# A change to a kernel

A Trainium2 kernel in raw Bass. Each change is traced through the code before it is run; then its result is given, and at the end why.

## The inputs

From the reference program:

~~~python
kernel_name = 'mk_recurrent_d2_jaxref_r8_4ff155'
~~~

The reference program's inputs, by name, type and shape:

~~~text
L0_attn_x: float32 [1, 1024, 256]
L0_attn_Wq: float32 [256, 512]
L0_attn_Wk: float32 [256, 128]
L0_attn_Wv: float32 [256, 128]
L0_attn_Wo: float32 [512, 256]
L0_attn_lambda_q1: float32 [16]
L0_attn_lambda_k1: float32 [16]
L0_attn_lambda_q2: float32 [16]
L0_attn_lambda_k2: float32 [16]
L0_attn_gn_w: float32 [512]
L0_attn_gn_b: float32 [512]
L0_ffn_weight: float32 [256, 256]
L0_ffn_bias: float32 [256]
L1_attn_Wq: float32 [256, 256]
L1_attn_Wk: float32 [256, 256]
L1_attn_Wv: float32 [256, 256]
L1_attn_Wo: float32 [256, 256]
L1_attn_bo: float32 [256]
L1_ffn_gate_w: float32 [16, 256]
L1_ffn_W1: float32 [16, 176, 256]
L1_ffn_W2: float32 [16, 256, 176]
L1_ffn_W3: float32 [16, 176, 256]
L1_ffn_Ws1: float32 [352, 256]
L1_ffn_Ws2: float32 [256, 352]
L1_ffn_Ws3: float32 [352, 256]
~~~

## The kernel

This version passes the check below. Parts that the changes do not touch are left out, as marked.

~~~python
from contextlib import ExitStack
import concourse.bass as bass
from concourse import mybir
from concourse.alu_op_type import AluOpType as ALU
ACT = mybir.ActivationFunctionType
F32 = mybir.dt.float32
BF16 = mybir.dt.bfloat16
F32R = mybir.dt.float32r
I32 = mybir.dt.int32
AX = mybir.AxisListType
P = 128
ROOM = 212800
T = 1024
NT = T // P
D = 256
KD = D // P
NC = T // 512
DH = 16
EPS = 1e-5
PARTS = 96
STACK = PARTS + 3
PAIR = 24
LEAD = 38
LAM0 = 0.2
E, I = 16, 176
SH = 2 * I
NI = E * I + SH
GI = -(-NI // P)
QPARTS = (0, 1, 2, 0, 1, 0)
KPARTS = (0, 0, 0, 1, 1, 2)
def score_blocks():
    out = []
    for c in range(NC):
        for j in range(4 * c + 4):
            q0 = max(512 * c, P * j)
            for m in range(2):
                out.append((c, j, m, q0, 512 * (c + 1) - q0))
    return out
def max_blocks():
    out = []
    for i in range(NT):
        for m in range(2):
            for c in range(1 + i // 4):
                out.append((i, m, c, min(512, P * (i + 1) - 512 * c)))
    return out
SB = score_blocks()
MB = max_blocks()
assert len(SB) == PAIR and len(MB) == PAIR
def program(nc, x, wq, wk, wv, wo, lams, gnw, gnb, fw, fb, wq1, wk1, wv1, wo1, bo, gate,
            w1, w3, w2, onehot, unit, ident, swap, late, sels, rope, out):
    ctx = ExitStack()
    KEEP, TOP = 34976 // 4, 76288 // 4
    MID = ROOM // 4 - KEEP - TOP
    keep_t = ctx.enter_context(nc.sbuf_tensor("keep", [P, KEEP], F32))
    top_t = ctx.enter_context(nc.sbuf_tensor("top", [P, TOP], F32))
    mid_c = ctx.enter_context(ExitStack())
    mid_t = mid_c.enter_context(nc.sbuf_tensor("mid", [P, MID], F32))
    keep, mid = [keep_t, 0, KEEP, False], [mid_t, 0, MID, False]
    tmp, high = [top_t, 0, TOP, False], [top_t, TOP, 0, True]
    def sb(name, shape, dt, at=tmp):
        size = 1
        for n in shape[1:]:
            size *= n
        w = -(-size * (2 if dt == BF16 else 4) // 32) * 8
        if at[3]:
            at[1] -= w
        first = at[1]
        if not at[3]:
            at[1] += w
        assert (tmp[1] <= high[1] if at[0] is top_t else at[1] <= at[2]), (name, tmp[1], high[1], at[1], at[2])
        v = at[0][0:shape[0], first:first + w]
        v = (v.bitcast(BF16) if dt == BF16 else v)[:, 0:size]
        if len(shape) == 2:
            return v
        dims = "abcd"[0:len(shape) - 1]
        return v.rearrange(f"p ({' '.join(dims)}) -> p {' '.join(dims)}", **dict(zip(dims, shape[1:])))
    def sem(name, c=ctx):
        return c.enter_context(nc.semaphore(name))
    def linker(eng, s):
        n = [0]
        def link(ins):
            n[0] += 1
            ins.then_inc(s, 1)
            eng.wait_ge(s, n[0])
        return link
    with ctx:
        ps = ctx.enter_context(nc.psum_tensor("ps", [P, 8, 512], F32))
        psb = ps[:, :, :].bitcast(BF16)
        scr = nc.dram_tensor("part_scratch", [3, 5 * P, T], BF16, kind="Internal").ap()
        scr1 = nc.dram_tensor("part_scratch1", [3, 4 * P, T], BF16, kind="Internal").ap()
        xs = sb("xs", [P, NT, D], F32, keep)
        xn = sb("xn", [P, NT, D], F32, high)
        xT = sb("xT", [P, KD, T], F32, keep)
        g2 = sb("g2", [P, NT, D], F32, high)
        oh = sb("oh", [P, NT, 16, 32], F32, keep)
        idf = sb("idf", [P, P], F32, keep)
        idb = sb("idb", [P, P], BF16, keep)
        mkb = sb("mkb", [P, P], BF16, keep)
        sel = sb("sel", [P, 2, 66], F32, keep)
        lamv = sb("lamv", [P, 2], F32, keep)
        mv = sb("mv", [P, NT, 2], F32, keep)
        st6 = sb("st6", [P, NT, 6], F32, keep)
        rst = sb("rst", [P, NT], F32, keep)
        ve = sb("ve", [P, NT], F32, keep)
        mhalf = sb("mhalf", [P, NT], F32, keep)
        wo_s = sb("wo_s", [P, 4, D], F32, high)
        gn_s = sb("gn_s", [P, 2, 512], F32, high)
        spl = sb("spl", [P, 4, 3, 512], BF16, high)
        r1 = sb("r1", [P, 2, 512], F32, high)
        st16 = sb("st16", [P, 16, 6], F32, high)
        def combT(c):
            return oh[0:51, c, 8:16, :].rearrange("p h d -> p (h d)").bitcast(BF16)
        v0 = sb("v0", [P, 4, NT, 64], F32, mid)
        stack0 = sb("stack0", [P, 40, T], BF16, mid)
        ws = sb("ws", [P, 2, D], F32, mid)
        dqa = sb("dqa", [P, NT, D], BF16, mid)
        dqw = sb("dqw", [P, 2, D], BF16, mid)
        stk0 = [sem(f"stk0_{f}") for f in range(5)]
        stk1 = [sem(f"stk1_{f}") for f in range(4)]
        scr_ok = [sem(f"scr0_{n}") for n in range(4)]
        scr1_ok = [sem(f"scr1_{n}") for n in range(4)]
        UN = [(f, c) for f in (4, 0, 1, 2, 3) for c in range(NC)]
        UN1 = [(f, c) for f in (2, 0, 3, 1) for c in range(NC)]
        def stacked0(sp, u):
            f = UN[u][0]
            for v in (u - 1, u):
                sp.wait_ge(scr_ok[v % 4], 16 * (v // 4 + 1))
            base = 32 if f == 4 else 8 * f
            for n, j in enumerate(KPARTS if f == 4 else QPARTS):
                sp.dma_start(stack0[16 * n:16 * n + 16, base:base + 8, :],
                             scr[j, f * P:(f + 1) * P, :].rearrange("(m r) t -> r m t", r=16)).then_inc(stk0[f], 16)
        with ExitStack() as a:
            wq_s = sb("wq_s", [P, KD, 512], F32)
            swp = sb("swp", [P, P], F32)
            wk_s = sb("wk_s", [P, KD, P], F32)
            qs = sb("qs", [P, 2, 512], F32)
            wv_s = sb("wv_s", [P, KD, P], F32)
            rp = sb("rp", [P, 2, T], F32)
            tA = sb("tA", [P, 2, 512], F32)
            tB = sb("tB", [P, 2, 512], F32)
            mkf = tA[:, 0, 0:P]
            qf = sb("qf", [P, 2, 512], F32)
            lm = sb("lm", [P, 4, DH], F32)
            lp = sb("lp", [P, 2, DH], F32)
            ls = sb("ls", [P, 2], F32)
            le = sb("le", [P, 2], F32)
            ld_x, ld_w, ld_c, ld_f, ld_r = (sem(n, a) for n in ("ld_x", "ld_w", "ld_c", "ld_f", "ld_r"))
            stats, rstd, normed, ids = (sem(n, a) for n in ("stats", "rstd", "normed", "ids"))
            x_tr, xT_ok, proj, roped, added = (sem(n, a) for n in ("x_tr", "xT_ok", "proj", "roped", "added"))
            q_mm, qs_ok = sem("q_mm", a), sem("qs_ok", a)
            hi_ok, r1_ok, mid_ok, lo_ok = (
                sem(n, a) for n in ("hi_ok", "r1_ok", "mid_ok", "lo_ok"))
            v_mm, v_ok, v_clr = (sem(n, a) for n in ("v_mm", "v_ok", "v_clr"))
            lsum, lexp, dch, pch = (sem(n, a) for n in ("lsum", "lexp", "dch", "pch"))
            with nc.Block() as block:
                @block.sync
                def _(sp):
                    sp.dma_start(xs[:, :, :], x.rearrange("(t p) d -> p t d", p=P)).then_inc(ld_x, 16)
                    sp.dma_start(idf[:, :], ident).then_inc(ld_c, 16)
                    sp.dma_start(swp[:, :], swap).then_inc(ld_c, 16)
                    sp.dma_start(mkf, late).then_inc(ld_c, 16)
                    for t, w in ((wk_s, wk), (wv_s, wv), (wq_s, wq)):
                        sp.dma_start(t[:, :, :], w.rearrange("(c p) n -> p c n", p=P)).then_inc(ld_w, 16)
                    sp.dma_start(rp[:, :, :], rope.rearrange("m p t -> p m t")).then_inc(ld_r, 16)
                    sp.dma_start(ws[:, :, :], fw.rearrange("(c p) n -> p c n", p=P)).then_inc(ld_f, 16)
                    for n in range(4):
                        sp.dma_start(lm[:, n, :], lams[n].partition_broadcast(P)).then_inc(ld_f, 16)
                    sp.dma_start(gn_s[:, 0, :], gnw.partition_broadcast(P)).then_inc(ld_f, 16)
                    sp.dma_start(gn_s[:, 1, :], gnb.partition_broadcast(P)).then_inc(ld_f, 16)
                    sp.dma_start(wo_s[:, :, :], wo.rearrange("(c p) n -> p c n", p=P)).then_inc(ld_f, 16)
                    sp.dma_start(sel[:, :, :], sels.rearrange("m p k -> p m k")).then_inc(ld_f, 16)
                    sp.dma_start(stack0[PARTS:STACK, 32:40, :], unit[:, 0:8, :]).then_inc(stk0[4], 16)
                    for u, (f, c) in enumerate(UN):
                        sp.wait_ge(lo_ok, u + 1)
                        sp.dma_start(scr[:, f * P:(f + 1) * P, c * 512:(c + 1) * 512].rearrange("j p t -> p j t"),
                                     spl[:, u % 4, :, :]).then_inc(scr_ok[u % 4], 16)
                        if u in (3, 5):
                            stacked0(sp, u - 2)
                    sp.wait_ge(ld_f, 16 * 9)
                @block.gpsimd
                def _(pool):
                    link = linker(pool, pch)
                    link(nc.gpsimd.memset(v0[:, :, :, :], 0.0))
                    nc.gpsimd.memset(v0[:, :, :, 32:33], 1.0).then_inc(v_clr, 1)
                    nc.gpsimd.memset(mhalf[:, :], -0.5)
                    pool.wait_ge(stats, NT)
                    link(nc.gpsimd.tensor_scalar(ve[:, :], mv[:, :, 1], EPS, None, ALU.add))
                    nc.gpsimd.tensor_tensor(rst[:, :], ve[:, :], mhalf[:, :], ALU.pow).then_inc(rstd, 1)
                    for u in range(len(UN) + 2):
                        if u < len(UN):
                            pool.wait_ge(roped, u + 1)
                            if u >= 2:
                                pool.wait_ge(r1_ok, u - 1)
                            nc.gpsimd.tensor_tensor(qf[:, u % 2, :], tA[:, u % 2, :], tB[:, u % 2, :],
                                                    ALU.add).then_inc(added, 1)
                        if u >= 2:
                            pool.wait_ge(mid_ok, u - 1)
# ... lines 198 to 206 left out
                    def plain(u):
                        act.wait_ge(q_mm, u + 1)
                        if u >= 2:
                            act.wait_ge(proj, u - 1)
                        nc.scalar.copy(qs[:, u % 2, :], ps[:, 2 * (u % 3), :]).then_inc(qs_ok, 1)
                    plain(0)
                    for u in range(len(UN) + 1):
                        if u + 1 < len(UN):
                            plain(u + 1)
                        if u < len(UN):
                            act.wait_ge(added, u + 1)
                            if u >= 4:
                                act.wait_ge(scr_ok[u % 4], 16 * (u // 4))
                            nc.scalar.copy(spl[:, u % 4, 0, :], qf[:, u % 2, :]).then_inc(hi_ok, 1)
                        if u >= 1:
                            act.wait_ge(r1_ok, u)
                            nc.scalar.copy(spl[:, (u - 1) % 4, 1, :], r1[:, (u - 1) % 2, :]).then_inc(mid_ok, 1)
                    for n in range(2):
                        act.wait_ge(v_mm, n + 1)
                        nc.scalar.copy(v0[:, :, 4 * n:4 * n + 4, 0:32].rearrange("p k t d -> p t k d"),
                                       ps[:, 6 + n, :].rearrange("p (t k d) -> p t k d", t=4, k=4)).then_inc(v_ok, 1)
                    act.wait_ge(lsum, 1)
                    nc.scalar.activation(le[:, :], ls[:, :], ACT.Exp).then_inc(lexp, 1)
                @block.vector
                def _(dve):
                    link = linker(dve, dch)
                    dve.wait_ge(ld_c, 48)
                    nc.vector.tensor_copy(idb[:, :], idf[:, :]).then_inc(ids, 1)
                    nc.vector.tensor_copy(mkb[:, :], mkf)
                    dve.wait_ge(ld_x, 16)
                    for t in range(NT):
                        last = nc.vector.bn_stats(st6[:, t, :], xs[:, t, :])
                    link(last)
                    for t in range(NT):
                        nc.vector.bn_aggr(mv[:, t, :], st6[:, t, :]).then_inc(stats, 1)
                    dve.wait_ge(stats, NT)
                    dve.wait_ge(rstd, 1)
                    for t in range(NT):
                        nc.vector.tensor_scalar(xn[:, t, :], xs[:, t, :], mv[:, t, 0:1], rst[:, t:t + 1],
                                                ALU.subtract, ALU.mult).then_inc(normed, 1)
                    dve.wait_ge(ld_r, 16)
                    dve.wait_ge(ld_f, 16 * 9)
                    for n in range(2):
                        last = nc.vector.tensor_tensor(lp[:, n, :], lm[:, 2 * n, :], lm[:, 2 * n + 1, :], ALU.mult)
                    link(last)
                    nc.vector.tensor_reduce(ls[:, :], lp[:, :, :], AX.X, ALU.add).then_inc(lsum, 1)
                    nc.vector.memset(lamv[:, 0:1], 1.0)
                    for u in range(len(UN) + 1):
                        if u < len(UN):
                            f, c = UN[u]
                            dve.wait_ge(proj, u + 1)
                            if u >= 2:
                                dve.wait_ge(added, u - 1)
                            b = 2 * (u % 3)
                            nc.vector.tensor_tensor(tA[:, u % 2, :], ps[:, b, :], rp[:, 0, c * 512:(c + 1) * 512],
                                                    ALU.mult)
                            nc.vector.tensor_tensor(tB[:, u % 2, :], ps[:, b + 1, :],
# ... lines 264 to 271 left out
                    link(nc.vector.tensor_tensor(lamv[:, 1:2], le[:, 1:2], le[:, 0:1], ALU.subtract))
                    nc.vector.tensor_scalar(lamv[:, 1:2], lamv[:, 1:2], -LAM0, None, ALU.add)
                @block.tensor
                def _(pe):
# ... lines 276 to 284 left out
                    def swapped(u):
                        pe.wait_ge(qs_ok, u + 1)
                        nc.tensor.matmul(ps[:, 2 * (u % 3) + 1, :], swp[:, :], qs[:, u % 2, :], start=True,
                                         stop=True).then_inc(proj, 1)
                    for u, (f, c) in enumerate(UN):
                        if u < 3:
                            pe.wait_ge(xT_ok, 4 if u == 2 else 2 * (c + 1))
                        else:
                            pe.wait_ge(roped, u - 2)
                        w, o = (wk_s, 0) if f == 4 else (wq_s, f * P)
                        for k in range(KD):
                            last = nc.tensor.matmul(ps[:, 2 * (u % 3), :], w[:, k, o:o + P],
# ... lines 297 to 308 left out
        def attention(layer, stack, vall, N, loaded, late):
            first = layer == 0
            here = tmp if first else mid
            dv = 33 if first else 17
            ow = 32 if first else 16
            with ExitStack() as b:
                pr = sb(f"pr{layer}", [P, 4, 512], F32, here)
                osb = sb(f"osb{layer}", [P, 2, 512], F32, here)
                nm = sb(f"nm{layer}", [P, 2, 2, NT], F32, here)
                mx = sb(f"mx{layer}", [P, 2, 4, 2], F32, here)
                mr = sb(f"mr{layer}", [P, 2, 2 * NT], F32, here)
                mt = sb(f"mt{layer}", [P, P], BF16, here)
                zero = sb(f"zero{layer}", [P, 2 * NT], F32, here)
                mrow = sb(f"mrow{layer}", [48, P], BF16, here)
                def part(j):
                    return mt[:, 16 * j:16 * j + 16]
# ... lines 325 to 327 left out
                if first:
                    am, pw, iv = (sb(n, [P, 8], F32) for n in ("am", "pw", "iv"))
                    qa, qb = (sb(n, [P, D], F32) for n in ("qa", "qb"))
                    quant = sem("quant", b)
                tm = sb(f"tm{layer}", [P, 2, 4, 2, 32], F32, here) if first else None
                def s(name):
                    return sem(f"{name}{layer}", b)
                s_ready, s_maxed, st_ready, p_ready, multiplied = s("s_ready"), s("s_maxed"), s("st_ready"), s("p_ready"), s("multiplied")
                o_evac, sel_done, t_free = s("o_evac"), s("sel_done"), s("t_free")
                nm_ready, mt_ready, mt_T, mrow_ready, landed = s("nm_ready"), s("mt_ready"), s("mt_T"), s("mrow_ready"), s("landed")
                cleared, masked = s("cleared"), s("masked")
                inverted, weighed, halves, summed, pch = s("inverted"), s("weighed"), s("halves"), s("summed"), s("pch")
                BLOCKS = N * PAIR
                S_RING, AHEAD = 3, 2
                S_BANK, ST_BANK, ACC, TB = 0, S_RING, 5, 7
                MT_STEP = PAIR - 1 - LEAD % PAIR + 4
                SEL1, SEL0 = 7, 11
                QOPS = 11
                assert SEL0 < MT_STEP < PAIR < LEAD
                def out_number(n):
                    pair, k = divmod(n, PAIR)
                    return {SEL1: 2 * pair - 1, SEL0: 2 * pair}.get(k, -1)
                def queries(pair, m):
                    return stack[:, 2 * pair + m, :]
                def keys(pair, m):
                    return stack[:, (32 + 2 * (pair // 4) if first else 2 * N + 2 * pair) + m, :]
                def s_bank(n):
                    return S_BANK + n % (S_RING + AHEAD if n < PAIR else S_RING)
                def on_diagonal(n):
                    c, j, _, _, _ = SB[n % PAIR]
                    return j >= 4 * c
                def parts(c):
                    return tb[:, c, 0:8 * dv].rearrange("p (i m d) -> p i m d", i=4, m=2)
                with nc.Block() as block:
                    @block.tensor
                    def _(pe):
                        def max_step(n):
                            pair = n // PAIR
                            i, m, c, w = MB[n % PAIR]
                            if n % PAIR == 0:
                                loaded(pe, pair)
                            ring = S_RING + AHEAD if n < PAIR else S_RING
                            if n >= ring:
                                pe.wait_ge(s_maxed, n - ring + 1)
                            bank = ps[:, s_bank(n), :]
                            diag = c == i // 4
                            ins = nc.tensor.matmul(bank[:, 0:w], queries(pair, m)[0:PARTS, i * P:(i + 1) * P],
                                                   keys(pair, m)[0:PARTS, c * 512:c * 512 + w],
                                                   start=True, stop=not diag)
                            if diag:
                                ins = nc.tensor.matmul(bank[:, w - P:w], idb[:, :], mkb[:, :], start=False, stop=True)
                            ins.then_inc(s_ready, 1)
                        def score_step(n):
                            pair = n // PAIR
                            c, j, m, q0, w = SB[n % PAIR]
                            if n % PAIR == 0:
                                pe.wait_ge(landed, 48 * (pair + 1))
                            nc.tensor.matmul(ps[:, ST_BANK + n % AHEAD, 0:w],
                                             keys(pair, m)[0:STACK, j * P:(j + 1) * P],
                                             queries(pair, m)[0:STACK, q0:q0 + w],
                                             start=True, stop=True).then_inc(st_ready, 1)
                        def value_step(n):
                            pair = n // PAIR
                            c, j, m, q0, w = SB[n % PAIR]
                            if on_diagonal(n):
                                pe.wait_ge(masked, sum(map(on_diagonal, range(n + 1))))
                            if n % PAIR in (0, 8) and pair > 0:
                                pe.wait_ge(o_evac, 2 * (pair - 1) + c + 1)
                            if first:
                                r0, rw, v = 64 * m, 64, vall[:, pair // 4, j, :]
                                start, stop = j == 0, j == 4 * c + 3
                            else:
                                r0, rw, v = 32 * (m + 2 * c * (j % 2)), 32, vall[:, 2 * pair + m, j, :]
                                start, stop = j <= c, j >= 4 * c + 3 - c
                            nc.tensor.matmul(ps[r0:r0 + rw, ACC + c, q0 - 512 * c:512], v, pr[:, n % 4, 0:w],
                                             start=start, stop=stop).then_inc(multiplied, 1)
                        def maxima(pair, outputs):
                            pe.wait_ge(mt_ready, pair + 1)
                            if pair > 0:
                                pe.wait_ge(mrow_ready, pair)
                                pe.wait_ge(t_free, outputs)
                            nc.tensor.transpose(psb[:, TB, 0:P], mt[:, :], idb[:, :]).then_inc(mt_T, 1)
                        def sel_step(o, moved):
                            c = o % 2
                            pe.wait_ge(o_evac, o + 1)
                            pe.wait_ge(mrow_ready, moved)
                            if o > 0:
                                pe.wait_ge(t_free, o)
                            rows = P if first or c == 1 else 64
                            for i in range(4):
                                ins = nc.tensor.matmul(ps[:, TB, i * 2 * dv:(i + 1) * 2 * dv],
                                                       osb[0:rows, c, i * P:(i + 1) * P],
                                                       sel[0:rows, layer, 0:2 * dv], start=True, stop=True)
                            ins.then_inc(sel_done, 1)
                        for n in range(LEAD):
                            max_step(n)
# ... lines 424 to 443 left out
                    def _(act):
                        def exps(n):
                            w = SB[n % PAIR][4]
                            act.wait_ge(st_ready, n + 1)
                            if n >= 4:
                                act.wait_ge(multiplied, n - 3)
                            nc.scalar.activation(pr[:, n % 4, 0:w], ps[:, ST_BANK + n % AHEAD, 0:w], ACT.Exp,
                                                 scale=0.25).then_inc(p_ready, 1)
                        def evac(pair, c):
                            act.wait_ge(multiplied, PAIR * pair + (8 if c == 0 else PAIR))
                            if pair > 0:
                                act.wait_ge(sel_done, 2 * pair + c - 1)
                            rows = P if first or c == 1 else 64
                            nc.scalar.copy(osb[0:rows, c, :], ps[0:rows, ACC + c, :]).then_inc(o_evac, 1)
                        def outputs(o):
                            act.wait_ge(sel_done, o + 1)
                            if o >= 2:
                                act.wait_ge(summed, o - 1)
                            nc.scalar.copy(tb[:, o % 2, 0:8 * dv], ps[:, TB, 0:8 * dv]).then_inc(t_free, 1)
                        for n in range(AHEAD):
                            exps(n)
                        for n in range(BLOCKS):
                            if n + AHEAD < BLOCKS:
                                exps(n + AHEAD)
                            if n % PAIR == 8:
                                evac(n // PAIR, 0)
                            if n % PAIR == 0 and n > 0:
                                evac(n // PAIR - 1, 1)
                            if out_number(n) >= 0:
                                outputs(out_number(n))
                        evac(N - 1, 1)
                        outputs(2 * N - 1)
                    @block.vector
                    def _(dve):
                        def max_step(n):
                            pair, k = divmod(n, PAIR)
                            i, m, c, w = MB[k]
                            if k == 0 and pair >= 2:
                                dve.wait_ge(mt_ready, pair - 1)
                            dve.wait_ge(s_ready, n + 1)
                            bank = ps[:, s_bank(n), 0:w]
                            if i < 4:
                                ins = nc.vector.tensor_reduce(nm[:, pair % 2, m, i:i + 1], bank, AX.X, ALU.max,
                                                              negate=True)
                            else:
                                ins = nc.vector.tensor_reduce(mx[:, m, i - 4, c:c + 1], bank, AX.X, ALU.max)
                            ins.then_inc(s_maxed, 1)
                            if k == PAIR - 1:
                                dve.wait_ge(s_maxed, n + 1)
                                nc.vector.tensor_reduce(nm[:, pair % 2, :, 4:8], mx[:, :, :, :], AX.X, ALU.max,
                                                        negate=True).then_inc(nm_ready, 1)
                        def maxima(pair):
                            dve.wait_ge(mt_T, pair + 1)
                            if pair > 0:
                                dve.wait_ge(landed, 48 * pair)
                            nc.vector.tensor_copy(mrow[:, :], psb[0:48, TB, 0:P]).then_inc(mrow_ready, 1)
                        def invert(o):
                            dve.wait_ge(t_free, o + 1)
                            if o > 0:
                                dve.wait_ge(summed, o)
                            nc.vector.reciprocal(rs[:, :, :], parts(o % 2)[:, :, :, dv - 1]).then_inc(inverted, 1)
                        def head_stats(pair):
                            dve.wait_ge(summed, 2 * pair + 2)
                            nc.vector.bn_stats(st16[:, pair, :], oh[:, :, pair, :])
                        def mxfp4(piece, j):
                            t = piece - 2 if piece >= 2 else piece
                            src, dst = (xn, dqa) if piece >= 2 else (ws, dqw)
                            s3, d3, a3 = (v.rearrange("p (b e) -> p b e", e=32)
                                          for v in (src[:, t, :], dst[:, t, :], qa[:, :]))
                            wide = [P, 8, 32]
                            if j > 0 or piece > 0:
                                dve.wait_ge(quant, QOPS * piece + j)
                            if j == 0:
                                ins = nc.vector.tensor_reduce(am[:, :], s3, AX.X, ALU.max, apply_absolute_value=True)
                            if j == 1:
                                ins = nc.vector.tensor_scalar(am[:, :], am[:, :], 1.1754943508222875e-38, None, ALU.max)
                            if j == 2:
                                ins = nc.vector.tensor_scalar(pw[:, :].bitcast(I32), am[:, :].bitcast(I32), 0x7F800000,
                                                              None, ALU.bitwise_and)
                            if j == 3:
                                ins = nc.vector.tensor_scalar(iv[:, :].bitcast(I32), pw[:, :].bitcast(I32), -1.0,
                                                              float(254 << 23), ALU.mult, ALU.add)
                            if j == 4:
                                ins = nc.vector.scalar_tensor_tensor(a3, s3, 4.0, iv[:, :].unsqueeze(2).to_broadcast(wide),
                                                                     ALU.mult, ALU.mult)
                            if j == 5:
                                ins = nc.vector.tensor_scalar(qa[:, :], qa[:, :], 6.0, -6.0, ALU.min, ALU.max)
                            if j == 6:
                                ins = nc.vector.tensor_scalar(qb[:, :].bitcast(I32), qa[:, :].bitcast(I32), 0x7F800000,
                                                              None, ALU.bitwise_and)
                            if j == 7:
                                ins = nc.vector.tensor_scalar(qb[:, :], qb[:, :], 1.0, 0.75 * 2 ** 23, ALU.max, ALU.mult)
                            if j in (8, 9):
                                ins = nc.vector.tensor_tensor(qa[:, :], qa[:, :], qb[:, :],
                                                              ALU.add if j == 8 else ALU.subtract)
                            if j == 10:
                                ins = nc.vector.scalar_tensor_tensor(d3, a3, 0.25, pw[:, :].unsqueeze(2).to_broadcast(wide),
                                                                     ALU.mult, ALU.mult)
                            ins.then_inc(quant, 1)
                        for n in range(LEAD):
                            max_step(n)
# ... lines 545 to 562 left out
                    def _(pool):
# ... lines 564 to 566 left out
                        def split(pair):
                            pool.wait_ge(nm_ready, pair + 1)
                            if pair > 0:
                                pool.wait_ge(mt_T, pair)
                            a = nm[:, pair % 2, :, :].rearrange("p m i -> p (m i)")
                            nc.gpsimd.tensor_tensor(part(0), a, zero[:, :], ALU.add).then_inc(pch, 1)
                            pool.wait_ge(pch, 3 * pair + 1)
                            nc.gpsimd.tensor_tensor(mr[:, 0, :], a, part(0), ALU.subtract).then_inc(pch, 1)
                            pool.wait_ge(pch, 3 * pair + 2)
                            nc.gpsimd.tensor_tensor(part(1), mr[:, 0, :], zero[:, :], ALU.add).then_inc(pch, 1)
                            pool.wait_ge(pch, 3 * pair + 3)
                            nc.gpsimd.tensor_tensor(part(2), mr[:, 0, :], part(1), ALU.subtract).then_inc(mt_ready, 1)
                        def normalise(o):
# ... lines 580 to 588 left out
                            for m in range(2):
                                to = tm[:, c, :, m, :] if first else oh[:, 4 * c:4 * c + 4, pair, m * 16:m * 16 + 16]
                                ins = nc.gpsimd.tensor_tensor(to, parts(c)[:, :, m, 0:ow],
                                                              r[:, :, m].unsqueeze(2).to_broadcast([P, 4, ow]), ALU.mult)
                            if first:
                                ins.then_inc(halves, 1)
                                pool.wait_ge(halves, o + 1)
                                ins = nc.gpsimd.tensor_tensor(oh[:, 4 * c:4 * c + 4, pair, :], tm[:, c, :, 0, :],
                                                              tm[:, c, :, 1, :], ALU.add)
                            ins.then_inc(summed, 1)
                        def mask(n):
                            pool.wait_ge(p_ready, n + 1)
                            square = pr[:, n % 4, 0:P]
                            nc.gpsimd.affine_select(out=square, in_=square, pattern=[[1, P]], compare_op=ALU.is_ge,
                                                    fill=0.0, base=0, channel_multiplier=-1).then_inc(masked, 1)
# ... lines 604 to 613 left out
                    def _(sp):
                        def rows(pair):
                            sp.wait_ge(mrow_ready, pair + 1)
                            for j in range(3):
                                sp.dma_start(stack[PARTS + j:PARTS + j + 1, 2 * pair:2 * pair + 2, :]
                                             .rearrange("o m t -> o (m t)"),
                                             mrow[16 * j:16 * j + 16, :]).then_inc(landed, 16)
                        def weights(pair):
                            lo, hi = pair * NI // N, (pair + 1) * NI // N
                            for n, w in ((0, w1), (1, w3)):
                                sp.dma_start(w13[:, n, :, lo:hi], w[:, lo:hi].rearrange("(c p) n -> p c n", p=P)
                                             ).then_inc(ld_m, 16)
                            lo, hi = pair * (GI - 1) // N, (pair + 1) * (GI - 1) // N
                            sp.dma_start(w2s[:, lo:hi, :], w2[lo * P:hi * P, :].rearrange("(c p) n -> p c n", p=P)
                                         ).then_inc(ld_m, 16)
                        for pair in range(N):
                            rows(pair)
                            late(sp, pair)
                            if not first:
                                weights(pair)
                        if not first:
                            sp.dma_start(w2s[0:NI - (GI - 1) * P, GI - 1, :], w2[(GI - 1) * P:NI, :]).then_inc(ld_m, 16)
                        sp.wait_ge(landed, 48 * N)
        tmp[1] = 0
        def loaded0(pe, pair):
            if pair == 0:
                pe.wait_ge(stk0[4], 16 * 7)
            if pair % 4 == 0:
                pe.wait_ge(stk0[pair // 4], 16 * 6)
        def late0(sp, pair):
            if pair < 3:
                stacked0(sp, 5 + 2 * pair)
# ... lines 646 to 649 left out
        def stacked1(sp, u):
            f = UN1[u][0]
            for v in (u - 1, u):
                sp.wait_ge(scr1_ok[v % 4], 16 * (v // 4 + 1))
            for n, j in enumerate(QPARTS if f < 2 else KPARTS):
                sp.dma_start(stack1[16 * n:16 * n + 16, 8 * f:8 * f + 8, :],
                             scr1[j, f * P:(f + 1) * P, :].rearrange("(m r) t -> r m t", r=16)).then_inc(stk1[f], 16)
        middle(nc, locals())
        tmp[1], high[1] = 0, TOP
        w13 = sb("w13", [P, 2, KD, NI], F32, high)
        w2s = sb("w2s", [P, GI, D], F32, high)
        ld_m = sem("ld_m")
        def loaded1(pe, pair):
            if pair % 4 == 0:
                pe.wait_ge(stk1[2 + pair // 4], 16 * (6 if pair else 7))
                pe.wait_ge(stk1[pair // 4], 16 * 6)
        def late1(sp, pair):
            if pair < 2:
                stacked1(sp, 5 + 2 * pair)
# ... lines 669 to 671 left out
def middle(nc, env):
    ps, psb, xs, xn, xT, g2, oh = (env[n] for n in ("ps", "psb", "xs", "xn", "xT", "g2", "oh"))
    idf, mv, st6, rst, ve, mhalf, wo_s, gn_s = (
        env[n] for n in ("idf", "mv", "st6", "rst", "ve", "mhalf", "wo_s", "gn_s"))
    v1, spl, r1, stack1, scr1, idb, combT = (
        env[n] for n in ("v1", "spl", "r1", "stack1", "scr1", "idb", "combT"))
    st16, dqa, dqw, stk1 = (env[n] for n in ("st16", "dqa", "dqw", "stk1"))
    sb, sem, linker = env["sb"], env["sem"], env["linker"]
    with ExitStack() as a:
# ... lines 681 to 696 left out
        row = sb("row", [1, P], F32)
# ... lines 698 to 709 left out
        with nc.Block() as block:
# ... lines 711 to 725 left out
            def _(pool):
# ... lines 727 to 735 left out
                for t in range(NT):
                    pool.wait_ge(stats2, t + 1)
                    link(nc.gpsimd.tensor_scalar(ve[:, t:t + 1], mv[:, t, 1:2], EPS, None, ALU.add))
                    nc.gpsimd.tensor_tensor(rst[:, t:t + 1], ve[:, t:t + 1], mhalf[:, t:t + 1],
                                            ALU.pow).then_inc(rstd2, 1)
# ... lines 741 to 751 left out
                def transposed(t):
                    act.wait_ge(y_tr, t + 1)
                    if t >= 2:
                        act.wait_ge(s_ok, t - 1)
                    nc.scalar.mul(yT[:, t % 2, :], ps[:, t % 2, :], 1.0 - LAM0).then_inc(yT_ok, 1)
# ... lines 757 to 760 left out
                def value(t):
                    act.wait_ge(v_mm, t + 1)
                    nc.scalar.copy(v1[:, :, t, 0:16], ps[:, 6 + t % 2, 0:D].rearrange("p (h d) -> p h d", h=16)
                                   ).then_inc(v_ok, 1)
# ... lines 765 to 792 left out
            def norm2(dve, t):
                dve.wait_ge(stats2, t + 1)
                dve.wait_ge(rstd2, t + 1)
                nc.vector.tensor_scalar(xn[:, t, :], xs[:, t, :], mv[:, t, 0:1], rst[:, t:t + 1],
                                        ALU.subtract, ALU.mult).then_inc(xn_ok, 1)
            @block.vector
            def _(dve):
                link = linker(dve, dch)
                def ot(t):
                    return oh[:, t, :, :].rearrange("p h d -> p (h d)")
# ... lines 803 to 811 left out
                link(nc.vector.tensor_tensor(pm[:, :], pm[:, :], pm[:, :], ALU.mult))
                nc.vector.tensor_tensor(pq[:, :], pq[:, :], pm[:, :], ALU.add).then_inc(stats, 1)
                dve.wait_ge(tot, 2)
                nc.vector.tensor_scalar(var[:, :], ps[:, 7, 16:32], EPS, None, ALU.add).then_inc(stats, 1)
                dve.wait_ge(rstd, 1)
                def heads(v):
                    return v.rearrange("p (h d) -> p h d", h=16)
                def wide(v):
                    return v.unsqueeze(2).to_broadcast([P, 16, 32])
# ... lines 821 to 823 left out
                def gn(t):
                    if t >= 2:
                        dve.wait_ge(y_tr, t - 1)
                    b = y[:, t % 2, :]
                    link(nc.vector.tensor_tensor(b, ot(t), gn_s[:, 0, :], ALU.mult))
                    nc.vector.tensor_tensor(b, b, gn_s[:, 1, :], ALU.add).then_inc(y_ok, 1)
                gn(0)
                gn(1)
                for t in range(NT):
                    dve.wait_ge(f_th, 2 * (t // 2) + 2)
                    nc.vector.scalar_tensor_tensor(g2[:, t, :], g2[:, t, :], 1.0,
                                                   ps[:, 3 + t // 2, (t % 2) * D:(t % 2 + 1) * D],
                                                   ALU.add, ALU.mult).then_inc(g2_ok, 1)
                dve.wait_ge(g2_ok, NT)
                for t in range(NT):
# ... lines 839 to 843 left out
                    link(nc.vector.scalar_tensor_tensor(u2[:, t % 2, :], g2[:, t, :], 0.5, ps[:, 2 + t % 2, 0:D],
                                                        ALU.mult, ALU.mult))
                    nc.vector.tensor_tensor(xs[:, t, :], xs[:, t, :], u2[:, t % 2, :], ALU.add).then_inc(x_ok, 1)
                    dve.wait_ge(x_ok, t + 1)
                    link(nc.vector.bn_stats(st6[:, t, :], xs[:, t, :]))
# ... lines 849 to 851 left out
                def each(instruction):
                    for t in range(NT):
                        ins = instruction(t)
                    link(ins)
# ... lines 856 to 897 left out
            def _(pe):
                def tr(t):
                    pe.wait_ge(y_ok, t + 1)
                    if t >= 2:
                        pe.wait_ge(yT_ok, t - 1)
                    for k in range(4):
                        last = nc.tensor.transpose(ps[:, t % 2, k * P:(k + 1) * P], y[:, t % 2, k * P:(k + 1) * P],
                                                   idf[:, :])
                    last.then_inc(y_tr, 1)
# ... lines 907 to 916 left out
                for n, part in enumerate((pm, pq)):
                    pe.wait_ge(stats, n + 1)
                    nc.tensor.matmul(ps[:, 7, 16 * n:16 * n + 16], share[:, :], part[:, :], start=True,
                                     stop=True).then_inc(tot, 1)
                def values(t):
                    pe.wait_ge(ldw, 64)
# ... lines 923 to 935 left out
                for t in range(NT):
                    z = ps[:, 3 + t // 2, (t % 2) * D:(t % 2 + 1) * D]
                    for k in range(KD):
                        nc.tensor.matmul(z, aT[:, k, t * P:(t + 1) * P], wT[:, k, :], start=k == 0, stop=False)
                    nc.tensor.matmul(z, row[:, :], bia[:, :], start=False, stop=True).then_inc(f_mm, 1)
                tr(0)
                tr(1)
# ... lines 943 to 979 left out
def experts(nc, env):
    ps, xs, xT, oh, idf, combT = (env[n] for n in ("ps", "xs", "xT", "oh", "idf", "combT"))
    w13, w2s, ld_m, out = (env[n] for n in ("w13", "w2s", "ld_m", "out"))
    sb, sem = env["sb"], env["sem"]
    LAST = GI - 1
    UNITS = NC * GI
    PASSES = ((0, 0), (0, 1), (1, 0))
    def rows(i):
        return NI - LAST * P if isinstance(i, int) and i == LAST else P
    with ExitStack() as a:
        def new(name, shape, dt):
            return a.enter_context(nc.sbuf_tensor(name, shape, dt))
# ... lines 992 to 1013 left out
        def sweep(eng_fori, step):
            for c in range(NC):
                for i in range(4):
                    step(c, i, i)
                with eng_fori(2, 11) as g2:
                    for u in range(2):
                        step(c, u, 2 * g2 + u)
                for i in range(22, GI):
                    step(c, i, i)
        def slot(c, k):
            return (c * GI + k) % 2
        with nc.Block() as block:
            @block.sync
            def _(sp):
                sp.dma_start(wo1[:, :, :], env["wo1"].rearrange("(c p) n -> p c n", p=P)).then_inc(ld, 16)
                sp.dma_start(bo[:, :], env["bo"].partition_broadcast(P)).then_inc(ld, 16)
                sp.dma_start(ones[:, :], env["onehot"]).then_inc(ld, 16)
                for t in range(NT):
                    sp.wait_ge(fo_ok, t + 1)
                    sp.dma_start(out[t * P:(t + 1) * P, :], gg[:, t, :]).then_inc(stored, 16)
                sp.wait_ge(stored, 16 * NT)
            @block.tensor
            def _(pe):
# ... lines 1037 to 1053 left out
                def hidden(c, k, i):
# ... lines 1055 to 1070 left out
                    nc.tensor.matmul(ps[0:r, CB + b, :], ones[:, bass.ds(i * P, r)], combT(c),
                                     start=True, stop=True).then_inc(c_ok, 1)
                def down(c, k, i):
                    n, b, r = c * GI + i, slot(c, k), rows(i)
# ... lines 1075 to 1085 left out
                def step(c, k, i):
                    hidden(c, k, i)
                    if isinstance(i, int) and i < 2:
                        if c > 0:
                            down(c - 1, GI + i - 2, GI + i - 2)
                    else:
                        down(c, k, i - 2)
# ... lines 1093 to 1105 left out
                def high_w13(b, i):
                    r = rows(i)
                    nc.scalar.copy(wp[:, b, 0, :, 0:r],
                                   w13[:, :, :, bass.ds(i * P, r)].rearrange("p w c n -> p (w c) n")).then_inc(wh_ok, 1)
# ... lines 1110 to 1143 left out
            def _(pool):
                def low_w13(b, i, n):
                    r = rows(i)
                    pool.wait_ge(wh_ok, n + 1)
                    nc.gpsimd.tensor_tensor(wp[:, b, 1, :, 0:r],
                                            w13[:, :, :, bass.ds(i * P, r)].rearrange("p w c n -> p (w c) n"),
                                            wp[:, b, 0, :, 0:r].bitcast(F32), ALU.subtract).then_inc(wl_ok, 1)
# ... lines 1151 to 1156 left out
                def step(c, k, i):
                    n, b, r = c * GI + i, slot(c, k), rows(i)
                    if not (isinstance(n, int) and n + 2 >= UNITS):
                        low_w13(b, (i + 2) % GI if isinstance(i, int) else i + 2, n + 2)
                    pool.wait_ge(w2h_ok, n + 1)
                    nc.gpsimd.tensor_tensor(w2p[0:r, b, 1, :],
                                            w2s[0:r, bass.ds(i, 1), :].rearrange("p i d -> p (i d)"),
                                            w2p[0:r, b, 0, :].bitcast(F32), ALU.subtract).then_inc(w2l_ok, 1)
                    pool.wait_ge(gh_ok, n + 1)
                    nc.gpsimd.tensor_tensor(gp[0:r, b, 1, :], g[0:r, b, :], gp[0:r, b, 0, :].bitcast(F32),
                                            ALU.subtract).then_inc(gl_ok, 1)
                sweep(nc.gpsimd.Fori, step)
                for t in range(NT):
                    pool.wait_ge(gated, t + 1)
                    nc.gpsimd.tensor_tensor(gg[:, t, :], gg[:, t, :], xs[:, t, :], ALU.add).then_inc(fo_ok, 1)
            @block.vector
            def _(dve):
# ... lines 1174 to 1177 left out
                for q in range(4):
                    dve.wait_ge(s_mm, q + 1)
                    nc.vector.tensor_tensor(s1[:, 2 * q:2 * q + 2, :],
                                            ps[:, 4 + q, :].rearrange("p (t d) -> p t d", t=2),
                                            bo[:, :].unsqueeze(1).to_broadcast([P, 2, D]), ALU.add).then_inc(s1_ok, 1)
                def step(c, k, i):
                    n, b, r = c * GI + i, slot(c, k), rows(i)
                    dve.wait_ge(th_ok, n + 1)
                    nc.vector.scalar_tensor_tensor(a1[0:r, b, :], th[0:r, b, :], 1.0, ps[0:r, H1 + b, :],
                                                   ALU.add, ALU.mult).then_inc(a1_ok, 1)
                    dve.wait_ge(a1_ok, n + 1)
                    nc.vector.tensor_tensor(a3[0:r, b, :], a1[0:r, b, :], ps[0:r, H3 + b, :],
# ... lines 1190 to 1197 left out
                for t in range(NT):
                    dve.wait_ge(ty_ok, t + 1)
                    b = gg[:, t, :]
                    nc.vector.scalar_tensor_tensor(b, ty[:, t % 2, :], 1.0, ps[:, t, 0:D],
                                                   ALU.add, ALU.mult).then_inc(gg_ok, 1)
                    dve.wait_ge(gg_ok, t + 1)
                    nc.vector.scalar_tensor_tensor(b, b, 0.5, s1[:, t, :], ALU.mult, ALU.mult).then_inc(gated, 1)
def kernel(**inputs):
# ... lines 1206 to 1209 left out
    def arr(n):
        return np.asarray(inputs[n])
    nq, nk = np.arange(P)[:, None], np.arange(P)[None, :]
    late = np.where(nk > nq, np.float32(-1e30), np.float32(0))
# ... lines 1214 to 1225 left out
    onehot = np.tile(expert[None, :] == np.arange(E + 1)[:, None], (3, 1)).astype(_mybir.dt.np(_mybir.dt.bfloat16))
# ... lines 1227 to 1243 left out
    for n, a in data.items():
        a = np.ascontiguousarray(a)
        arrays["in_" + n] = a
        args[n] = nc.dram_tensor("in_" + n, a.shape, _mybir.dt.from_np(a.dtype), kind="ExternalInput").ap()
    out = nc.dram_tensor("out", (T, D), _mybir.dt.float32, kind="ExternalOutput").ap()
# ... lines 1249 to 1252 left out
~~~

## The check

Each version is built for the chip and then run in the instruction-level simulator with its race detector on. The run must end, and the outputs must be finite and agree with the reference within bounds. A version can fail by a data race, a semaphore race, a deadlock, NaN or inf, wrong values, a read of memory that it has not written, or a refusal by the build. The simulator fills memory that was never written with NaN and refuses most reads of bytes that still belong to an earlier tile.

## Change 1, to the kernel above

~~~diff
--- before.py
+++ after.py
@@ -49,7 +49,7 @@
 def program(nc, x, wq, wk, wv, wo, lams, gnw, gnb, fw, fb, wq1, wk1, wv1, wo1, bo, gate,
             w1, w3, w2, onehot, unit, ident, swap, late, sels, rope, out):
     ctx = ExitStack()
-    KEEP, TOP = 34976 // 4, 76288 // 4
+    KEEP, TOP = 39072 // 4, 76288 // 4
     MID = ROOM // 4 - KEEP - TOP
     keep_t = ctx.enter_context(nc.sbuf_tensor("keep", [P, KEEP], F32))
     top_t = ctx.enter_context(nc.sbuf_tensor("top", [P, TOP], F32))
@@ -95,7 +95,8 @@
         oh = sb("oh", [P, NT, 16, 32], F32, keep)
         idf = sb("idf", [P, P], F32, keep)
         idb = sb("idb", [P, P], BF16, keep)
-        mkb = sb("mkb", [P, P], BF16, keep)
+        msk = sb("msk", [P, 512], F32, keep)
+        junk = sb("junk", [P, 2, 512], BF16, keep)
         sel = sb("sel", [P, 2, 66], F32, keep)
         lamv = sb("lamv", [P, 2], F32, keep)
         mv = sb("mv", [P, NT, 2], F32, keep)
@@ -138,7 +139,6 @@
             rp = sb("rp", [P, 2, T], F32)
             tA = sb("tA", [P, 2, 512], F32)
             tB = sb("tB", [P, 2, 512], F32)
-            mkf = tA[:, 0, 0:P]
             qf = sb("qf", [P, 2, 512], F32)
             lm = sb("lm", [P, 4, DH], F32)
             lp = sb("lp", [P, 2, DH], F32)
@@ -158,7 +158,7 @@
                     sp.dma_start(xs[:, :, :], x.rearrange("(t p) d -> p t d", p=P)).then_inc(ld_x, 16)
                     sp.dma_start(idf[:, :], ident).then_inc(ld_c, 16)
                     sp.dma_start(swp[:, :], swap).then_inc(ld_c, 16)
-                    sp.dma_start(mkf, late).then_inc(ld_c, 16)
+                    sp.dma_start(msk[:, 384:512], late).then_inc(ld_c, 16)
                     for t, w in ((wk_s, wk), (wv_s, wv), (wq_s, wq)):
                         sp.dma_start(t[:, :, :], w.rearrange("(c p) n -> p c n", p=P)).then_inc(ld_w, 16)
                     sp.dma_start(rp[:, :, :], rope.rearrange("m p t -> p m t")).then_inc(ld_r, 16)
@@ -232,7 +232,7 @@
                     link = linker(dve, dch)
                     dve.wait_ge(ld_c, 48)
                     nc.vector.tensor_copy(idb[:, :], idf[:, :]).then_inc(ids, 1)
-                    nc.vector.tensor_copy(mkb[:, :], mkf)
+                    nc.vector.memset(msk[:, 0:384], 0.0)
                     dve.wait_ge(ld_x, 16)
                     for t in range(NT):
                         last = nc.vector.bn_stats(st6[:, t, :], xs[:, t, :])
@@ -370,12 +370,9 @@
                             if n >= ring:
                                 pe.wait_ge(s_maxed, n - ring + 1)
                             bank = ps[:, s_bank(n), :]
-                            diag = c == i // 4
                             ins = nc.tensor.matmul(bank[:, 0:w], queries(pair, m)[0:PARTS, i * P:(i + 1) * P],
                                                    keys(pair, m)[0:PARTS, c * 512:c * 512 + w],
-                                                   start=True, stop=not diag)
-                            if diag:
-                                ins = nc.tensor.matmul(bank[:, w - P:w], idb[:, :], mkb[:, :], start=False, stop=True)
+                                                   start=True, stop=True)
                             ins.then_inc(s_ready, 1)
                         def score_step(n):
                             pair = n // PAIR
@@ -482,9 +479,14 @@
                                 dve.wait_ge(mt_ready, pair - 1)
                             dve.wait_ge(s_ready, n + 1)
                             bank = ps[:, s_bank(n), 0:w]
-                            if i < 4:
-                                ins = nc.vector.tensor_reduce(nm[:, pair % 2, m, i:i + 1], bank, AX.X, ALU.max,
-                                                              negate=True)
+                            if c == i // 4:
+                                low = i < 4
+                                if n >= 2:
+                                    dve.wait_ge(s_maxed, n - 1)
+                                to = nm[:, pair % 2, m, i:i + 1] if low else mx[:, m, i - 4, c:c + 1]
+                                ins = nc.vector.tensor_tensor_reduce(
+                                    junk[:, n % 2, 0:w], bank, msk[:, 512 - w:512], -1.0 if low else 1.0,
+                                    3e38 if low else -3e38, ALU.add, ALU.min if low else ALU.max, to)
                             else:
                                 ins = nc.vector.tensor_reduce(mx[:, m, i - 4, c:c + 1], bank, AX.X, ALU.max)
                             ins.then_inc(s_maxed, 1)
~~~

### Trace

1. Hunks in order.
 - `KEEP` goes from 34976 to 39072 bytes. `MID` is the remainder, so it loses 4096 bytes.
 - `mkb` (bf16 [P,128]) leaves `keep`. `msk` (F32 [P,512]) and `junk` (bf16 [P,2,512]) enter it.
 - The alias `mkf` over `tA[:, 0, 0:P]` goes.
 - The `late` DMA now targets `msk[:, 384:512]`, still on `ld_c`.
 - The Vector copy into `mkb` becomes a memset of `msk[:, 0:384]`.
 - The PE `max_step` loses the mask matmul. The remaining matmul has `stop=True` and carries `s_ready`.
 - The Vector `max_step` uses `tensor_tensor_reduce` on diagonal blocks, with an added wait on `s_maxed`.

2. Space in `keep`.
 - Before: xs 8192, xT 8192, oh 16384, idf 512, idb 256, mkb 256, sel 528 rounded to 544, lamv 32, mv 64, st6 192, and rst, ve, mhalf 32 each. The sum is 34720 of 34976.
 - After: minus 256, plus 2048 and 2048, giving 38560 of 39072. It fits with 512 spare.

3. Space in `mid` for layer 0.
 - `MID` is now 212800 - 39072 - 76288 = 97440 bytes.
 - v0 4·8·64·4 = 8192, stack0 40·1024·2 = 81920, ws 2048, dqa 4096, dqw 1024: 97280.
 - It fits with 160 spare, so the assertion in `sb` holds for these names.

4. Space in `mid` for layer 1, where `here` is `mid`.
 - The allocations of `stack1` and `v1` are left out. Their uses imply 32 entries of 1024 bf16 (65536 bytes) and, with a 32-column value operand, 16·8·32·4 = 16384.
 - Then pr 8192, osb 4096, nm 128, mx 64, mr 128, mt 256, zero 64, mrow 256. Together this is 95104, leaving 2336.
 - The tiles of the left-out lines (`tb` and `rs` among them) need about 1088 bytes for two rows of 8·17 floats, plus tens of bytes. Even a 264-wide `tb` takes 2112. That is close, but nothing printed exceeds the limit.
 - `experts` allocates in its own `nc.sbuf_tensor` calls in left-out lines, so its total cannot be formed. This stays a residual risk.

5. Who writes `msk` before the first read?
 - Columns 384..511 come from the DMA `sp.dma_start(msk[:, 384:512], late)`. Vector executes `dve.wait_ge(ld_c, 48)`, all three transfers of 16, before going on.
 - Columns 0..383 come from the memset on Vector in the first block. The two ranges are disjoint, so the memset needs no ordering against the DMA.
 - The reads are on Vector in the attention block. Could a same-engine read see stale bytes? The memset is followed by bn_stats instructions, then `link(last)`, then many more waited instructions and the end of the block. The Trainium skill's vector page warns of stale reads only where no semaphore or intervening op separates the two; here the wait in `link(last)` and the end of the block close it.
 - `tA` loses its early DMA writer. Its first write is now the rope multiply, and its Pool read waits on `roped`.

6. Is any reader of the removed names left? `mkb` was read only in the removed matmul and `mkf` only in the removed copy and DMA. The lists that `middle` and `experts` take from `env` name neither. `idb` is still written and still used by the transpose in `maxima`.

7. PE side. Each `max_step` now issues one matmul with start and stop into columns 0:w of its bank and increments `s_ready` once. The count per step is unchanged at one. The ring wait `s_maxed >= n - ring + 1` still precedes reuse of the bank. PE never touches the bank between its `s_ready` increment and Vector's completion, so no bank collision arises.

8. Shapes on the diagonal.
 - i=0, c=0: w=128, mask slice 384:512, the triangle only.
 - i=3: w=512, slice 0:512, zeros then triangle over columns 384..511, which is where block i=3 has its diagonal.
 - i=4, c=1: w=min(512, 640-512)=128.
 - i=7, c=1: w=512.
 - For i>=4 with c=0 the block is full and takes the plain `tensor_reduce`. The old mask matmul wrote `w - P:w`, the same columns.

9. Values.
 - For i<4 the operands are scale -1, seed 3e38, ADD then MIN. With out = (in0 + in1)·scale, masked entries become about 1e30 and the minimum is the negated maximum, matching `negate=True`.
 - For i>=4 they are scale 1, seed -3e38, MAX, into `mx`, negated later by the pair's final reduce.
 - Could `scale` apply to in0 alone? Then masked entries would turn to -1e30 and the minimum would be ruined. The argument order (scale, scalar, ops, accumulator) fits the first reading, but the Trainium skill does not define this call. This is a risk, not a finding.
 - 1e30 lies inside bf16 range, and 3e38 is finite in fp32. `junk` is never read, and the accumulator output is F32.

10. Operand rules. in0 is PSUM and in1 is SBUF. The Trainium skill's PSUM page allows at most one tensor input from PSUM, which is met. The bf16 output goes to SBUF, so the narrow-PSUM-write rule does not apply. Only one input is in SBUF, so the quadrant hang clause cannot name it.

11. Ordering of `junk` and the accumulator.
 - Slot n%2 was last written by step n-2 at the latest. `s_maxed >= n - 1` means steps 0..n-2 are complete: n=2 waits for 1, n=24 for 23, the last n for n-1. Only Vector increments it and earlier steps are already issued, so the wait cannot block for ever.
 - Layer 1 restarts at n=0 in a new block with a new semaphore, after the previous block ended.
 - The final reduce of a pair waits `s_maxed >= n + 1` at k=23, so both accumulator columns of `mx` have landed. For `nm`, the k==0 wait `mt_ready >= pair - 1` still protects slot reuse from pair 2 on, and `nm_ready` still follows all 24 steps.
 - Next pair's write of `mx` is many steps after that reduce. In between run other Vector ops of the same in-order queue, and the reduce has read long before.

12. Weighing. Buffers, mask alignment, counts and rings all close. What remains is the unseen space in `experts` and the scale semantics of the fused reduce. The riskiest new access is the repeated write of `junk`, closed by `dve.wait_ge(s_maxed, n - 1)`. A pass is forecast.

Verdict before the run: it passes the check (chance of passing: 77 in 100).

### Result

The version passed the check. It also gave the right result on a Trainium2 chip.

## Why change 1 passed

A near version failed with a data race:

~~~text
RaceCondition: Single-core race (core 0)
WRITE(keep) without proper synchronization with prior op WRITE(keep) which is DVE instruction #63, but this WRITE is only synchronized with DVE instructions through #62.
Prior Instruction I-4323 : DVE TENSOR_TENSOR_REDUCE_ADD_MIN wait:S[s_ready0]>=1 out=[dt.bfloat16@keep_set+17792:[[19024, 128], [1, 128]], dt.float32@top_set+3072:[[19072, 128], [1, 1]]] in=[dt.float32@ps_set:[[4096, 128], [1, 128]], dt.float32@keep_set+8768:[[9512, 128], [1, 128]], 300000000000000000000000000000000000000, -1] isa_opcode=174 verify=True op_name=TENSOR_TENSOR_REDUCE_ADD_MIN rd1_en=True subdim=0 shape=CustomDveShape.TTSS imm2=0.0 row=1 perf_max=0 stateful=False 
[cut]
~~~

From that version to this one:

~~~diff
--- before.py
+++ after.py
@@ -50,5 +50,5 @@
             w1, w3, w2, onehot, unit, ident, swap, late, sels, rope, out):
     ctx = ExitStack()
-    KEEP, TOP = 38048 // 4, 76288 // 4
+    KEEP, TOP = 39072 // 4, 76288 // 4
     MID = ROOM // 4 - KEEP - TOP
     keep_t = ctx.enter_context(nc.sbuf_tensor("keep", [P, KEEP], F32))
@@ -97,5 +97,5 @@
         idb = sb("idb", [P, P], BF16, keep)
         msk = sb("msk", [P, 512], F32, keep)
-        junk = sb("junk", [P, 512], BF16, keep)
+        junk = sb("junk", [P, 2, 512], BF16, keep)
         sel = sb("sel", [P, 2, 66], F32, keep)
         lamv = sb("lamv", [P, 2], F32, keep)
@@ -482,7 +482,9 @@
                             if c == i // 4:
                                 low = i < 4
+                                if n >= 2:
+                                    dve.wait_ge(s_maxed, n - 1)
                                 to = nm[:, pair % 2, m, i:i + 1] if low else mx[:, m, i - 4, c:c + 1]
                                 ins = nc.vector.tensor_tensor_reduce(
-                                    junk[:, 0:w], bank, msk[:, 512 - w:512], -1.0 if low else 1.0,
+                                    junk[:, n % 2, 0:w], bank, msk[:, 512 - w:512], -1.0 if low else 1.0,
                                     3e38 if low else -3e38, ALU.add, ALU.min if low else ALU.max, to)
                             else:
~~~

The version holds because every fused reduce must write a throwaway result to `junk`, and two such writes to one slot are now separated by a wait. This is the easiest place to break, since nothing reads `junk` and it looks harmless.

`if n >= 2: dve.wait_ge(s_maxed, n - 1)` means that steps 0 to n-2 have completed. `junk[:, n % 2, 0:w]` means that step n-1, the only one possibly unfinished, used the other slot or, where it is a plain `tensor_reduce`, wrote no `junk` at all.

The near version had one `junk` row and no wait. Its message names the prior write as the reduce waiting on `s_ready0` >= 1, that is n=0, with output at element 17792 of `keep`. Counted in bf16 that is byte 35584: 33536 bytes of xs to idb plus 2048 of `msk`, so `junk`. The second instruction is cut off; it is likely n=1, also diagonal.

The deciding rule fits the message: the checker wants two Vector writes of the same bytes ordered by a wait or an explicit drain, program order not sufficing. The Vector skill page states only the read-after-write case. In the kernel before the change these steps wrote only distinct `nm` or `mx` columns within a pair. The near version on a chip: not run.

The trace in hindsight. The forecast was right. Step 11 decided it: `n - 1` is reached at 1 for n=2 and 23 for n=24, and slots alternate, as recounted. 

Sums recounted: 38560 of 39072 bytes in `keep`, 97280 of 97440 in `mid`, 95104 with 2336 left in layer 1.

Step 4 inferred the left-out `stack1`, `v1` and `tb` shapes; the space in `experts` was also unseen. The build settles that both fit. Step 9 guessed that the scale multiplies the sum; the right values in simulator and on chip settle that. For reuse of `mx` by the next pair, step 11 leaned on distance in the queue, "long before", rather than on a counted wait.

To carry over. When a fused Vector reduce is given a dummy output that nothing reads, check that successive writes to it are ordered by a semaphore wait whose count matches the number of slots, or by an explicit drain, because the checker treats them as real writes.
